# A change to a kernel

A Trainium2 kernel in raw Bass. Each change is traced through the code before it is run; then its result is given, and at the end why.

## The inputs

The reference program's inputs, by name, type and shape:

~~~text
L0_attn_hidden_states: float32 [1, 1024, 512]
L0_attn_Wq_a: float32 [512, 192]
L0_attn_q_a_ln_w: float32 [192]
L0_attn_Wq_b: float32 [192, 6144]
L0_attn_Wkv_a: float32 [512, 128]
L0_attn_kv_a_ln_w: float32 [64]
L0_attn_Wkv_b: float32 [64, 8192]
L0_attn_Wo: float32 [4096, 512]
L0_ffn_weight: float32 [512, 512]
L0_ffn_bias: float32 [512]
L0_ffn_lora_A: float32 [3, 16, 512]
L0_ffn_lora_B: float32 [3, 512, 16]
L0_ffn_lora_start_indices: int32 [4]
L1_attn_wq: float32 [512, 512]
L1_attn_bq: float32 [512]
L1_attn_wk: float32 [512, 128]
L1_attn_bk: float32 [128]
L1_attn_wv: float32 [512, 128]
L1_attn_bv: float32 [128]
L1_ffn_weight: float32 [512, 512]
L2_attn_w_q: float32 [512, 512]
L2_attn_w_k: float32 [512, 512]
L2_attn_w_v: float32 [512, 512]
L2_attn_w_o: float32 [512, 512]
L2_ffn_gate_w: float32 [1376, 512]
L2_ffn_up_w: float32 [1376, 512]
L2_ffn_down_w: float32 [512, 1376]
L2_ffn_gate_scale: float32 []
L2_ffn_up_scale: float32 []
L2_ffn_down_scale: float32 []
L3_attn_w_down: float32 [128, 512]
L3_attn_b_down: float32 [128]
L3_attn_w_up: float32 [512, 128]
L3_attn_b_up: float32 [512]
L3_attn_gate1: float32 []
L3_attn_hy_in_w: float32 [552, 128]
L3_attn_hy_conv_w: float32 [288, 1, 7]
L3_attn_hy_conv_b: float32 [288]
L3_attn_hy_dt_bias: float32 [4]
L3_attn_hy_A_log: float32 [4]
L3_attn_hy_D: float32 [4]
L3_attn_hy_fcD_w: float32 [4, 256]
L3_attn_hy_norm_w: float32 [256]
L3_attn_hy_out_w: float32 [128, 256]
L3_ffn_gate_w: float32 [8, 512]
L3_ffn_base_w: float32 [512, 512]
L3_ffn_base_b: float32 [512]
L3_ffn_lora_A: float32 [8, 16, 512]
L3_ffn_lora_B: float32 [8, 512, 16]
~~~

## The kernel

This version passes the check below. Parts that the changes do not touch are left out, as marked.

~~~python
from contextlib import ExitStack
import numpy as np
import concourse.bass as bass
from concourse import mybir
P = 128
T = 1024
NT = T // P
D = 512
KC = D // P
LN_EPS = 1e-5
ALU = mybir.AluOpType
ACT = mybir.ActivationFunctionType
# ... lines 13 to 19 left out
class Chip:
    def __init__(self, nc, ctx, consts):
        self.nc, self.ctx = nc, ctx
        self.consts = consts
        self.x = self.sb("x", [P, NT, D])
        self.f = self.sb("f", [P, NT, D])
        self.yT = self.sb("yT", [P, KC, T])
        self.ident = self.sb("ident", [P, P])
        self.neghalf = self.sb("neghalf", [P, 16])
        self.stats = self.sb("stats", [P, 2, NT, 6])
        self.moments = self.sb("moments", [P, 2, NT, 2])
        self.prepared = self.sb("prepared", [P, 2, 2, NT])
        self.applied = self.sb("applied", [P, 2, 2, NT])
        self.normed = False
        self.out = None
        self.ps = ctx.enter_context(nc.psum_tensor("ps", [P, 8, 512], F32))
        self.count = {}
        self.sems = {}
    def sb(self, name, shape, dt=F32):
        return self.ctx.enter_context(self.nc.sbuf_tensor(name, shape, dt))
    def sem(self, name):
        if name not in self.sems:
            self.sems[name] = self.ctx.enter_context(self.nc.semaphore(name))
            self.count[name] = 0
        return self.sems[name]
# ... lines 45 to 48 left out
        sem, base = self.sem(name), self.base(name)
# ... lines 50 to 70 left out
class Norms:
    GPSIMD_SUMS = (0, 1)
    def __init__(self, chip, residual, last, f_rows=None):
        self.chip, self.residual, self.last = chip, residual, last
        self.f_rows = f_rows
        self.passes = ([0] if residual else []) + ([] if last else [1])
        steps = [[(n, k - 2 * n * residual) for n in self.passes] for k in range(NT // 2 + 2)]
        self.steps = [[(n, p) for n, p in step if 0 <= p < NT // 2] for step in steps]
        self.order = [at for step in self.steps for at in step]
        self.base = {kind: chip.base("ln_" + kind)
                     for kind in ("stats", "prepared", "pow", "applied", "scaled", "added", "summed")}
        N = len(self.order)
        chip.spent(ln_stats=4 * N, ln_prepared=2 * N, ln_pow=N, ln_applied=N, ln_scaled=2 * N,
                   ln_added=len(self.GPSIMD_SUMS) * residual,
                   ln_summed=(NT // 2 - len(self.GPSIMD_SUMS)) * residual)
# ... lines 86 to 91 left out
        chip, nc = self.chip, self.chip.nc
# ... lines 93 to 117 left out
    def gpsimd(self, pool):
        chip, nc = self.chip, self.chip.nc
        s_prepared, s_pow, s_applied, s_scaled, s_added = (
            chip.sem("ln_" + n) for n in ("prepared", "pow", "applied", "scaled", "added"))
        def add(p):
# ... lines 123 to 138 left out
        chip, nc = self.chip, self.chip.nc
# ... lines 140 to 151 left out
        chip = self.chip
# ... lines 153 to 159 left out
    chip.normed = True
    f_rows = chip.sem("f_rows")
    norms = Norms(chip, True, chip.last, (f_rows, chip.base("f_rows")))
    chip.spent(f_rows=NT)
    return f_rows, norms
def renorm(chip, name, add_f, loads=None):
    nc, ps, f = chip.nc, chip.ps, chip.f
    norms = None if chip.normed else Norms(chip, bool(add_f), False)
    chip.normed = False
# ... lines 169 to 203 left out
    chip.spent(ln_turned=NT)
# ... lines 205 to 222 left out
def l0_ffn(chip, add_f, W, bias, A, B, starts, want):
    nc, ps, yT = chip.nc, chip.ps, chip.yT
# ... lines 225 to 227 left out
    s_m, s_low, s_lowT = (chip.sem("l0f_" + n) for n in ("mask", "low", "lowT"))
    with ExitStack() as mem:
# ... lines 230 to 237 left out
        lowT = mem.enter_context(nc.sbuf_tensor("l0f_lowT", [NA * R, T], F32))
# ... lines 239 to 293 left out
def l1_ffn(chip, add_f, W):
    nc, ps, yT = chip.nc, chip.ps, chip.yT
# ... lines 296 to 364 left out
def l2_ffn(chip, add_f, G, U, DN, gs, us, ds):
    nc, ps, yT = chip.nc, chip.ps, chip.yT
# ... lines 367 to 454 left out
def l3_attn(chip, add_f, WD, bd, WU, bu, gate, IN, conv_w, conv_b, Dh, FCD, norm_w, OUT):
    nc, ps, yT = chip.nc, chip.ps, chip.yT
    DIN, NH = 2 * P, 4
    s_pr, s_e = (chip.sem("l3a_" + n) for n in ("prepared", "gate_exp"))
    s_pe, s_act, s_dve, s_pool = (chip.sem("l3a_" + n) for n in ("pe_done", "act_done", "dve_done", "pool_done"))
    with ExitStack() as mem:
        def sb(name, shape, dt=F32):
            return mem.enter_context(nc.sbuf_tensor("l3a_" + name, shape, dt))
# ... lines 463 to 476 left out
        ones = sb("ones", [P, 2])
# ... lines 478 to 539 left out
        chip.spent(l3a_pe_done=2)
# ... lines 541 to 657 left out
def l3_ffn(chip, add_f, GT, W, bias, A, B, iota):
    nc, ps, yT = chip.nc, chip.ps, chip.yT
    E, R = 8, 16
    s_w, b_w = chip.shared("weights_loaded", 16 * 6)
    s_low, s_r, s_e, s_lw, s_t, s_lT = (
        chip.sem("l3f_" + n) for n in ("low", "route", "exp", "weighted", "turned", "lowT"))
    with ExitStack() as mem:
        def sb(name, shape, dt=F32):
            return mem.enter_context(nc.sbuf_tensor("l3f_" + name, shape, dt))
# ... lines 667 to 771 left out
HD = 16
HEADS = 32
GROUP = 4
# ... lines 775 to 780 left out
def rows_out(chip, name, W):
    nc, ps, f, yT = chip.nc, chip.ps, chip.f, chip.yT
    s_w, b_w = chip.shared("weights_loaded", 16)
    s_row, b_row = chip.shared("rows", NT)
    s_t, s_c = (chip.sem(name + n) for n in ("_out_turned", "_out_copied"))
# ... lines 786 to 825 left out
def split_qk(chip, name, mem, a, kv_heads, rope, add_f, q_parts, k_parts, wv, bv, vext):
    nc, ps, yT = chip.nc, chip.ps, chip.yT
    NV = kv_heads * HD
    def sb(n, shape, dt=F32):
        return mem.enter_context(nc.sbuf_tensor(f"{name}_{n}", shape, dt))
    wq, wk = sb("wq", [P, KC, D]), sb("wk", [P, KC, NV])
    if rope:
        cos, sin = sb("cos", [P, T]), sb("sin", [P, T])
# ... lines 834 to 836 left out
    part = sb("part", [P, 2, 3, T], BF16)
    rest = sb("rest", [P, 2, T])
    s_mm, s_part, s_lo = (chip.sem(f"{name}_{n}") for n in ("qk", "high_mid", "rest_low"))
# ... lines 840 to 857 left out
    tiles = [(u, i) for u, unit in enumerate(units) for i in range(len(unit[2]))]
# ... lines 859 to 871 left out
    renorm(chip, name, add_f, loads=loads)
# ... lines 873 to 972 left out
def attend(chip, name, mem, a, KH, SCALE, q_parts, k_parts, wv, bv, vext):
    nc, ps, f = chip.nc, chip.ps, chip.f
    def sb(n, shape, dt=F32):
        return mem.enter_context(nc.sbuf_tensor(f"{name}_{n}", shape, dt))
# ... lines 977 to 982 left out
    mx = sb("mx", [P, GROUP, NT, 2])
    mcol = sb("mcol", [P, 2, NT, GROUP // 2], BF16)
    mrow = sb("mrow", [GROUP // 2, 2, T], BF16)
# ... lines 986 to 996 left out
    O = ps[:, 4:6, :]
# ... lines 998 to 1025 left out
    with nc.Block() as block:
        @block.sync
        def _(sp):
            sp.dma_start(ident16[:], a["ident16"]).then_inc(s_c, 16)
            def load(g, par):
                row = 0
                for part, n in Q_RUNS:
                    src = q_parts[part, :, bass.ds(g * GROUP, GROUP), :].rearrange("r h t -> r (h t)")
                    sp.dma_start(q6[row:row + n * HD, par, :, :].rearrange("r h t -> r (h t)"),
                                 src.unsqueeze(0).broadcast_to([n, HD, GROUP * T])).then_inc(s_ld[par], 16)
                    row += n * HD
                row = 0
                for part, n in K_RUNS:
                    src = k_parts[part:part + n, :, bass.ds(g * KH, KH), :].rearrange("s r h t -> s r (h t)")
                    sp.dma_start(k6[row:row + n * HD, par, :, :].rearrange("r h t -> r (h t)"),
                                 src).then_inc(s_ld[par], 16)
                    row += n * HD
# ... lines 1043 to 1070 left out
        def _(pe):
            def max_chunk(g, par, turn, n, first=False):
                m, c = n // 2, n % 2
                hh, qt = m // NT, m % NT
                if n == 0:
                    pe.wait_ge(s_ld[par], turn * LOADS + LOADS)
                    if not first:
                        pe.wait_ge(s_mrow, g * 2)
                if m:
                    pe.wait_ge((s_red0, s_red1)[c], g * TILES + m)
                nc.tensor.matmul(MB[c], q6[0:ROWS, par, hh, qt * P:(qt + 1) * P],
                                 k6[0:ROWS, par, kh(hh), 512 * c:512 * c + 512],
                                 start=True, stop=True).then_inc(s_mm, 1)
# ... lines 1084 to 1097 left out
            def scores(g, par, s):
                j, hh = s // GROUP, s % GROUP
                if s in (0, 2):
                    pe.wait_ge(s_row[s // 2], g * 16 + 16)
                for c in range(2):
                    mm = nc.tensor.matmul(ST[s % 2][:, c, :], k6[:, par, kh(hh), j * P:(j + 1) * P],
                                          q6[:, par, hh, 512 * c:512 * c + 512], start=True, stop=True)
                mm.then_inc(s_st, 1)
# ... lines 1106 to 1119 left out
            def group(g, par, next_turn, first, last):
                after = (par + 1) % SLOTS
                def chunks(s, k):
                    for n in range(CHUNKS):
                        if not last and SLOT_OF[n] == (s, k):
                            if n == HALF_CHUNKS + TURN_LAG:
                                pe.wait_ge(s_mrow, g * 2 + 3)
                            max_chunk(g + 1, after, next_turn, n)
                            if n == HALF_CHUNKS + TURN_LAG - 1:
                                max_turn(g + 1, 0)
# ... lines 1130 to 1168 left out
        def _(act):
# ... lines 1170 to 1172 left out
            def o_out(g):
                act.wait_ge(s_pv, g * NT + NT)
                nc.scalar.copy(osb[:], O.rearrange("p b n -> p (b n)")).then_inc(s_oev, 1)
            def group(g, first, last):
                for s in range(STEPS):
                    act.wait_ge(s_st, g * STEPS + s + 1)
# ... lines 1179 to 1186 left out
            for i in range(2):
                if bv is None:
                    for t in range(4 * i, 4 * i + 4):
                        act.wait_ge(s_vmm, t + 1)
                        nc.scalar.copy(vext[:, t, :, 0:HD], v_rows(t)).then_inc(s_vout, 1)
# ... lines 1192 to 1198 left out
        def _(dve):
            def v_out(t):
                dve.wait_ge(s_vmm, t + 1)
                nc.vector.tensor_tensor(vext[:, t, :, 0:HD], v_rows(t), bv[:].rearrange("p (h e) -> p h e", e=HD),
                                        ALU.add).then_inc(s_vout, 1)
            def maxima(g, done=None, with_v=False):
                for n in range(CHUNKS):
# ... lines 1206 to 1208 left out
                    dve.wait_ge(s_mm, g * CHUNKS + n + 1)
# ... lines 1210 to 1213 left out
                    if n % HALF_CHUNKS == HALF_CHUNKS - 1:
# ... lines 1215 to 1217 left out
                        nc.vector.tensor_reduce(mcol[:, i, :, :].rearrange("p t h -> p h t"), mx[:, 2 * i:2 * i + 2], AX.X,
                                                ALU.max, negate=True).then_inc(s_neg, 1)
            def epilogue(g):
                dve.wait_ge(s_ot, g + 1)
                both = O.rearrange("p b (t h e) -> p (b t) h e", h=GROUP, e=2 * HD)
                nc.vector.reciprocal(rden[:], both[:, :, :, HD]).then_inc(s_rd, 1)
# ... lines 1224 to 1236 left out
MLA_HEADS = 32
Q_RANK, KV_RANK, NOPE, ROPE, VD = 192, 64, 128, 64, 128
HALF = ROPE // 2
PAIRS = MLA_HEADS // 2
RMS_EPS = 1e-6
MAX_CHUNKS = []
# ... lines 1243 to 1248 left out
NMAX = len(MAX_CHUNKS)
def l0_attn(chip, add_f, a):
    nc, ps = chip.nc, chip.ps
    flat = chip.f[:].rearrange("p t d -> p (t d)")
    qT0, qT1, kT = flat[:, 0:T], flat[:, T:2 * T], flat[:, 2 * T:3 * T]
    cext = flat[:, 3 * T:4 * T].rearrange("p (t e) -> p t e", t=NT)
    with ExitStack() as mem:
        k_high = mem.enter_context(nc.sbuf_tensor("l0a_k_high", [P, T], F32R))
        k_low = mem.enter_context(nc.sbuf_tensor("l0a_k_low", [P, T], F32R))
        wo = mem.enter_context(nc.sbuf_tensor("l0a_wo", [P, PAIRS, D], F32))
        o_dram = nc.dram_tensor("l0a_o", (PAIRS, P, T), F32).ap()
        s_in = [chip.sem(f"l0a_o_loaded{i}") for i in range(3)]
        s_stored = chip.sem("l0a_o_stored")
# ... lines 1262 to 1267 stand in the diff
                    parts.enter_context(nc.sbuf_tensor("l0a_" + n, [P, MLA_HEADS * ROPE], F32R))
                    for n in ("pe_high", "pe_low", "pe_rest"))
# ... lines 1270 to 1278 stand in the diff
        w_high = mem.enter_context(nc.sbuf_tensor("l0a_w_high", [P, 2, D], F32R))
        w_low = mem.enter_context(nc.sbuf_tensor("l0a_w_low", [P, 2, D], F32R))
        s_high, s_low, s_used = (chip.sem("l0a_" + n) for n in ("high_parts", "low_parts", "pair_used"))
        s_row, b_row = chip.shared("rows", NT)
        s_f, norms = stage_norms(chip)
        with nc.Block() as block:
            @block.sync
            def _(sp):
                for i in range(3, PAIRS):
                    sp.wait_ge(s_low, 2 * (i - 3) + 1)
                    if i == PAIRS - 1:
                        sp.wait_ge(s_stored, 16 * PAIRS)
                    sp.dma_start(o[:, i % 3, :], o_dram[i]).then_inc(s_in[i % 3], 16)
                norms.sync(sp)
            @block.tensor
            def _(pe):
                def product(t, i, last):
                    rows = slice(t * P, (t + 1) * P)
                    for k, (oo, ww) in enumerate(((o_high, w_high), (o_low, w_high), (o_high, w_low))):
                        mm = nc.tensor.matmul(ps[:, t, :], oo[:, i % 2, rows], ww[:, i % 2, :],
                                              start=i == 0 and k == 0, stop=last and k == 2)
                    return mm
                for i in range(PAIRS - 2):
                    pe.wait_ge(s_low, 2 * i + 2)
# ... lines 1303 to 1305 left out
                pe.wait_ge(s_low, 2 * PAIRS)
                for t in range(NT):
                    product(t, PAIRS - 2, False)
                    product(t, PAIRS - 1, True).then_inc(s_row, 1)
            @block.scalar
            def _(act):
                for i in range(PAIRS):
                    act.wait_ge(s_in[i % 3], 16 * (i // 3 + 1))
                    if i >= 2:
                        act.wait_ge(s_used, i - 1)
                    nc.scalar.copy(o_high[:, i % 2, :], o[:, i % 3, :]).then_inc(s_high, 1)
                    nc.scalar.copy(w_high[:, i % 2, :], wo[:, i, :]).then_inc(s_high, 1)
# ... lines 1318 to 1322 left out
            def _(dve):
                for i in range(PAIRS):
                    dve.wait_ge(s_high, 2 * i + 1)
                    nc.vector.tensor_tensor(o_low[:, i % 2, :], o[:, i % 3, :], o_high[:, i % 2, :],
                                            ALU.subtract).then_inc(s_low, 1)
                    dve.wait_ge(s_high, 2 * i + 2)
                    nc.vector.tensor_tensor(w_low[:, i % 2, :], wo[:, i, :], w_high[:, i % 2, :],
                                            ALU.subtract).then_inc(s_low, 1)
# ... lines 1331 to 1337 left out
def latents(chip, mem, add_f, a, qT0, qT1, kT, k_high, k_low, cext, pe_high, pe_low, pe_rest):
    nc, ps, yT = chip.nc, chip.ps, chip.yT
    NW = Q_RANK + KV_RANK + ROPE
    def sb(n, shape, dt=F32):
        return mem.enter_context(nc.sbuf_tensor("l0a_" + n, shape, dt))
# ... lines 1343 to 1345 left out
    cos, sin = sb("cos_t", [P, NT, HALF]), sb("sin_t", [P, NT, HALF])
# ... lines 1347 to 1352 left out
    s_pe_in, s_pe_high = (chip.sem("l0a_" + n) for n in ("pe_loaded", "pe_high_cast"))
    s_w, b_w = chip.shared("weights_loaded", 80)
    s_mm, s_sq, s_ms, s_rs, s_qn, s_kf, s_rt, s_z, s_t, s_c = (
        chip.sem("l0a_" + n) for n in ("latent", "squares", "mean", "rms", "qn", "kf", "rot", "pad",
# ... lines 1357 to 1370 left out
    with nc.Block() as block:
        @block.tensor
        def _(pe):
            pe.wait_ge(s_w, b_w + 80)
            for t in range(NT):
# ... lines 1376 to 1378 left out
                mm.then_inc(s_mm, 1)
# ... lines 1380 to 1388 left out
        def _(act):
            act.wait_ge(s_pe_in, 32)
            nc.scalar.copy(pe_high[:], pe0[:]).then_inc(s_pe_high, 1)
            nc.scalar.copy(pe_rest[0:64, :], pe1[:]).then_inc(s_pe_high, 1)
            for t in range(NT):
                act.wait_ge(s_mm, t + 1)
# ... lines 1395 to 1410 left out
            nc.scalar.copy(k_high[:], kT).then_inc(s_c, 1)
        @block.gpsimd
        def _(pool):
            nc.gpsimd.memset(qn[:, :, Q_RANK:2 * P], 0.0).then_inc(s_z, 1)
            nc.gpsimd.memset(cext[:, :, KV_RANK:P], 1.0).then_inc(s_z, 1)
# ... lines 1416 to 1419 left out
        def _(dve):
# ... lines 1421 to 1425 left out
            dve.wait_ge(s_mm, NT)
            dve.wait_ge(s_sq, 2 * NT)
            ra = ps[:, 0:NT, Q_RANK + KV_RANK:Q_RANK + KV_RANK + HALF]
            rb = ps[:, 0:NT, Q_RANK + KV_RANK + HALF:NW]
            for k, (x, y) in enumerate(((ra, cos), (rb, sin), (ra, sin), (rb, cos))):
                nc.vector.tensor_tensor(tmp[:, k], x, y[:], ALU.mult).then_inc(s_rt, 1)
            dve.wait_ge(s_rt, 4)
            nc.vector.tensor_tensor(kf[:, :, KV_RANK:KV_RANK + HALF], tmp[:, 0], tmp[:, 1], ALU.subtract).then_inc(s_kf, 1)
            nc.vector.tensor_tensor(kf[:, :, KV_RANK + HALF:P], tmp[:, 2], tmp[:, 3], ALU.add).then_inc(s_kf, 1)
            for k, n in enumerate((Q_RANK, KV_RANK)):
                nc.vector.tensor_scalar(ms[:, k, :], ss[:, k, :], 1.0 / n, RMS_EPS, ALU.mult, ALU.add).then_inc(s_ms, 1)
            dve.wait_ge(s_rs, 1)
            for t in range(NT):
                dve.wait_ge(s_qn, t + 1)
                nc.vector.scalar_tensor_tensor(out=kf[:, t, 0:KV_RANK], in0=ps[:, t, Q_RANK:Q_RANK + KV_RANK],
                                               scalar=rs[:, 1, t:t + 1], in1=wkv[:], op0=ALU.mult,
                                               op1=ALU.mult).then_inc(s_kf, 1)
            dve.wait_ge(s_kf, NT + 2)
            nc.vector.tensor_copy(cext[:, :, 0:KV_RANK], kf[:, :, 0:KV_RANK])
            dve.wait_ge(s_t, 3)
            nc.vector.tensor_copy(kT, ps[:, 4:6, :].rearrange("p b n -> p (b n)")).then_inc(s_k, 1)
# ... lines 1447 to 1467 stand in the diff
        return ps[:, 2 + 2 * (p % 2):4 + 2 * (p % 2), :]
    def wide(banks):
        return banks.rearrange("p b n -> p (b n)")
    def absorbed_at(p):
        return 4 * p if p else 1
    def vo_at(p):
        return 4 * p + (5 if p + 1 < PAIRS else 4)
    def high_at(p):
        return 6 * p + 4 if p else 5
    with nc.Block() as block:
        @block.sync
        def _(sp):
            def load(p):
                def ld(dst, src):
                    sp.dma_start(dst, src).then_inc(s_ld[p % SLOTS], 16)
                two = slice(2 * p, 2 * p + 2)
                ld(wqn[:, p % SLOTS], a["l0a_wqnT"][two].rearrange("h p r -> p h r"))
                ld(wk[:, p % SLOTS], a["l0a_wkT"][two].rearrange("h p r -> p h r"))
                ld(wv[:, p % SLOTS], a["l0a_wvT"][two].rearrange("h p r -> p h r"))
                ld(woh[:, p % SLOTS], a["l0a_wo"][two].rearrange("h p r -> p h r"))
# ... lines 1488 to 1511 stand in the diff
                s = p % SLOTS
                pe.wait_ge(s_ld[s], 64 * (p // SLOTS + 1))
                for i in range(2):
                    nc.tensor.matmul(AB[:, 64 * i:64 * i + 64], wqn[:, s, i, 0:P], wk[:, s, i, :], start=True, stop=True)
# ... lines 1516 to 1518 left out
            def project(banks, high, low, rest):
                for c in range(2):
# ... lines 1521 to 1524 left out
                    nc.tensor.matmul(banks[:, c, :], rest, n_high[:, 1, cut], start=False, stop=False)
                    mm = nc.tensor.matmul(banks[:, c, :], rest, n_low[:, 1, cut], start=False, stop=True)
# ... lines 1527 to 1529 left out
            pe.wait_ge(s_dve, 3)
            for p in range(PAIRS):
                s = p % SLOTS
                pair = slice(P * p, P * p + P)
                if p >= 2:
                    pe.wait_ge(s_act, 6 * p - 5)
                    pe.wait_ge(s_dve, 5 * p - 2)
                project(pe_banks(p), pe_high[:, pair], pe_low[:, pair], pe_rest[:, pair]).then_inc(s_pe, 1)
                pe.wait_ge(s_act, high_at(p))
                pe.wait_ge(s_dve, 5 * p + 5)
# ... lines 1540 to 1549 left out
        def _(act):
            def absorbed(p):
                act.wait_ge(s_pe, absorbed_at(p))
                nc.scalar.copy(ab_high[:], AB[:, 0:P]).then_inc(s_act, 1)
                nc.scalar.copy(ab_rest[0:64, :], AB[0:64, P:2 * P]).then_inc(s_act, 1)
            nc.scalar.copy(n_high[:, 0, :], qT0).then_inc(s_act, 1)
            for i in range(2):
                nc.scalar.copy(n_high[64 * i:64 * i + 64, 1, :], qT1[0:64, :]).then_inc(s_act, 1)
            absorbed(0)
            for p in range(PAIRS):
                act.wait_ge(s_pe, 4 * p + 2)
                if p >= 2:
                    act.wait_ge(s_pool, 2 * p - 2)
                raw = wide(pe_banks(p))
                for i in range(2):
# ... lines 1565 to 1579 stand in the diff
                nc.gpsimd.tensor_tensor(turned[0:64, b, :], turned[0:64, b, :], sin[0:64, :], ALU.mult).then_inc(s_pool, 1)
# ... lines 1581 to 1587 stand in the diff
            def absorbed(p):
                dve.wait_ge(s_act, high_at(p))
                nc.vector.tensor_tensor(ab_low[:], AB[:, 0:P], ab_high[:], ALU.subtract).then_inc(s_dve, 1)
                nc.vector.tensor_tensor(ab_rest[64:128, :], AB[0:64, P:2 * P], ab_rest[0:64, :],
                                        ALU.subtract).then_inc(s_dve, 1)
            dve.wait_ge(s_act, 1)
            nc.vector.tensor_tensor(n_low[:, 0, :], qT0, n_high[:, 0, :], ALU.subtract).then_inc(s_dve, 1)
            dve.wait_ge(s_act, 2)
            for i in range(2):
# ... lines 1597 to 1603 stand in the diff
                dve.wait_ge(s_pe, 4 * p + 2)
                if p >= 2:
                    dve.wait_ge(s_pool, 2 * p - 2)
                for i in range(2):
# ... lines 1608 to 1646 stand in the diff
        return ps[:, 6 + (par + n) % 2, :]
    def spans(j):
        return [(max(P * j, 512 * c), 512 * c + 512) for c in range(2) if P * j < 512 * c + 512]
# ... lines 1650 to 1659 stand in the diff
                sp.dma_start(o_dram[pair].rearrange("a p t -> p (a t)"), oT[:]).then_inc(s_ost, 16)
            def spread(h, done_pair=None):
                sp.wait_ge(s_os, h + 1)
                sp.dma_start(rows8[:], osum[KV_RANK:KV_RANK + 1, :]).then_inc(s_r8, 16)
                if done_pair is not None:
                    store_pair(bass.ds(done_pair, 1), h)
                sp.wait_ge(s_rd, h + 1)
# ... lines 1667 to 1674 stand in the diff
                load(i * 2 + 5, 1)
                spread(i * 2 + 1)
                load(i * 2 + 6, 0)
                spread(i * 2 + 2, i)
            load(NH - 1, 1)
            spread(NH - 5)
            for h in range(NH - 4, NH):
                spread(h, None if h % 2 else h // 2 - 1)
            sp.wait_ge(s_pl, NH * NT)
            sp.wait_ge(s_ost, 16 * (PAIRS - 1))
            for i in range(3):
                sp.dma_start(chip.yT[:, i, :], o_dram[i]).then_inc(s_in[i], 16)
# ... lines 1687 to 1697 stand in the diff
                    if not first:
                        pe.wait_ge(s_mrow, h)
                else:
                    pe.wait_ge(s_red, h * NMAX + n - 1)
                mm = nc.tensor.matmul(b[:, 0:width], q_high[:, par, qt * P:(qt + 1) * P],
                                      k_high[:, 512 * c:512 * c + width],
                                      start=True, stop=dg is None)
                if dg is not None:
                    mm = nc.tensor.matmul(b[:, dg:dg + P], unit[:], mask[:], start=False, stop=True)
                mm.then_inc(s_mm, 1)
# ... lines 1708 to 1717 stand in the diff
                    keys = slice(j * P, (j + 1) * P)
                    nc.tensor.matmul(out, k_high[:, keys], q_high[:, par, lo:hi], start=True, stop=False)
                    nc.tensor.matmul(out, k_high[:, keys], q_low[:, par, lo:hi], start=False, stop=False)
                    nc.tensor.matmul(out, k_low[:, keys], q_high[:, par, lo:hi], start=False, stop=False)
                    mm = nc.tensor.matmul(out, ones[:], mrow[:, par, lo:hi], start=False, stop=not diagonal)
                    if diagonal:
                        mm = nc.tensor.matmul(ST[j % 2][:, lo:lo + P], mask[:], unit[:], start=False, stop=True)
                mm.then_inc(s_st, 1)
            def pv(h, j):
                pe.wait_ge(s_ph, h * NT + j + 1)
                pe.wait_ge(s_pl, h * NT + j + 1)
                for lo, hi in spans(j):
                    for k, (cc, pp) in enumerate(((c_high, p_high), (c_low, p_high), (c_high, p_low))):
# ... lines 1731 to 1752 stand in the diff
                    if j == 1 and not first:
                        pe.wait_ge(s_os, h)
# ... lines 1755 to 1773 stand in the diff
            def head(h):
                for j in range(NT):
                    pool.wait_ge(s_ph, h * NT + j + 1)
                    nc.gpsimd.tensor_tensor(p_low[:, j % 4, P * j:T], prob[:, j % 4, P * j:T],
                                            p_high[:, j % 4, P * j:T], ALU.subtract).then_inc(s_pl, 1)
            with pool.Fori(0, NH) as h:
                head(h)
        @block.scalar
        def _(act):
            def cast(par, turn):
                act.wait_ge(s_q[par], turn * 16 + 16)
                nc.scalar.copy(q_high[:, par, :], q32[:, par, :]).then_inc(s_high, 1)
            def head(h, par, next_turn, first, second=False):
                for j in range(NT):
                    act.wait_ge(s_st, h * NT + j + 1)
                    if not (first and j < 4):
                        act.wait_ge(s_pl, h * NT + j - 3)
                    nc.scalar.activation(prob[:, j % 4, P * j:T], ST[j % 2][:, P * j:T], ACT.Exp,
                                         scale=SCALE).then_inc(s_exp, 1)
                    if j == 0 and not first:
                        if not second:
                            act.wait_ge(s_on, h - 1)
                        lift(h - 1)
                    act.wait_ge(s_exp, h * NT + j + 1)
                    if not (first and j < 4):
                        act.wait_ge(s_pv, h * NT + j - 3)
                    nc.scalar.copy(p_high[:, j % 4, P * j:T], prob[:, j % 4, P * j:T]).then_inc(s_ph, 1)
                if next_turn is not None:
                    cast(par, next_turn)
# ... lines 1803 to 1811 stand in the diff
                head(i * 2, 0, i + 1, False)
                head(i * 2 + 1, 1, i + 1, False)
            head(NH - 2, 0, None, False)
            head(NH - 1, 1, None, False)
            act.wait_ge(s_on, NH - 1)
            lift(NH - 1)
# ... lines 1818 to 1824 stand in the diff
                for n, (qt, c, width, _) in enumerate(MAX_CHUNKS):
                    if n == 6 and done is not None:
                        invert(done)
                    dve.wait_ge(s_mm, h * NMAX + n + 1)
                    nc.vector.tensor_reduce(mx[:, qt, c:c + 1], bank(par, n)[:, 0:width], AX.X,
                                            ALU.max).then_inc(s_red, 1)
                dve.wait_ge(s_red, h * NMAX + NMAX)
                nc.vector.tensor_reduce(mcol[:, 0:NT], mx[:], AX.X, ALU.max, negate=True).then_inc(s_neg, 1)
                dve.wait_ge(s_mt, h + 1)
                nc.vector.tensor_tensor(mrow[0:NT, par, :].rearrange("r (t q) -> r t q", t=NT),
                                        bank(par, NMAX)[0:NT, 0:P].unsqueeze(1).broadcast_to([NT, NT, P]), diag[:],
                                        ALU.mult).then_inc(s_mrow, 1)
            def invert(h):
                dve.wait_ge(s_r8, h * 16 + 16)
                nc.vector.reciprocal(recip8[:], rows8[:]).then_inc(s_rd, 1)
            def finish(h, par, pair, stored=True):
                dve.wait_ge(s_rb, h * 16 + 16)
                if par == 0 and stored:
# ... lines 1843 to 1864 stand in the diff
            finish(0, 0, 0, stored=False)
            rest(3, 1)
            prepare(3, 1, 1)
            finish(1, 1, 0)
            with dve.Fori(1, NH // 2 - 1) as i:
                rest(i * 2 + 2, 0)
                prepare(i * 2 + 2, 0, i * 2)
                finish(i * 2, 0, i)
                rest(i * 2 + 3, 1)
                prepare(i * 2 + 3, 1, i * 2 + 1)
                finish(i * 2 + 1, 1, i)
            for h in (NH - 2, NH - 1):
                invert(h)
                finish(h, h % 2, NH // 2 - 1)
def program(nc, a, out):
    with ExitStack() as ctx:
        chip = Chip(nc, ctx, a)
        chip.out = out
# ... lines 1883 to 1910 left out
def kernel(**inputs):
# ... lines 1912 to 1943 left out
    if "L1_attn" in LAYERS:
        p = "L1_attn_"
        cos, sin = _rope_tables(HD, T)
# ... lines 1947 to 1955 left out
    if "L0_attn" in LAYERS:
# ... lines 1957 to 1961 left out
        cos, sin = _rope_tables(ROPE, T)
# ... lines 1963 to 1965 left out
        h.update(l0a_wa=_np.concatenate([g[p + "Wq_a"], wkva[:, :KV_RANK], wkva[:, KV_RANK:][:, turn]], 1),
# ... lines 1967 to 1970 left out
                 l0a_mask=_np.triu(_np.full((P, P), -1e30), 1).astype(_ml.bfloat16),
                 l0a_diag=_np.repeat(_np.eye(NT, dtype=_np.float32)[:, :, None], P, 2),
# ... lines 1973 to 1986 left out
~~~

## The check

Each version is built for the chip and then run in the instruction-level simulator with its race detector on. The run must end, and the outputs must be finite and agree with the reference within bounds. A version can fail by a data race, a semaphore race, a deadlock, NaN or inf, wrong values, a read of memory that it has not written, or a refusal by the build. The simulator fills memory that was never written with NaN and refuses most reads of bytes that still belong to an earlier tile.

## Change 1, to the kernel above

~~~diff
--- before.py
+++ after.py
@@ -1262,6 +1262,7 @@
         q_dram = nc.dram_tensor("l0a_q", (MLA_HEADS, P, T), F32).ap()
         with ExitStack() as both:
             q32 = both.enter_context(nc.sbuf_tensor("l0a_q32", [P, 2, T], F32))
+            h = HeadTiles(nc, both)
             s_q = [chip.sem(f"l0a_q_loaded{i}") for i in range(2)]
             with ExitStack() as parts:
                 pe_high, pe_low, pe_rest = (
@@ -1270,9 +1271,9 @@
                 with ExitStack() as temp:
                     latents(chip, temp, add_f, a, qT0, qT1, kT, k_high, k_low, cext, pe_high, pe_low, pe_rest)
                 with ExitStack() as temp:
-                    mla_queries(chip, temp, a, qT0, qT1, pe_high, pe_low, pe_rest, q_dram, wo, q32, s_q)
+                    mla_queries(chip, temp, a, qT0, qT1, pe_high, pe_low, pe_rest, q_dram, wo, q32, s_q, h, cext)
             with ExitStack() as temp:
-                mla_heads(chip, temp, a, k_high, k_low, cext, q_dram, q32, s_q, o_dram, s_in, s_stored)
+                mla_heads(chip, temp, h, k_high, k_low, q_dram, q32, s_q, o_dram, s_in, s_stored)
         o = chip.yT
         o_high = mem.enter_context(nc.sbuf_tensor("l0a_o_high", [P, 2, T], F32R))
         o_low = mem.enter_context(nc.sbuf_tensor("l0a_o_low", [P, 2, T], F32R))
@@ -1447,21 +1448,36 @@
             dve.wait_ge(s_k, 1)
             dve.wait_ge(s_c, 1)
             nc.vector.tensor_tensor(k_low[:], kT, k_high[:], ALU.subtract)
-def mla_queries(chip, mem, a, qT0, qT1, pe_high, pe_low, pe_rest, q_dram, wo, q32, s_q):
+class HeadTiles:
+    CV = KV_RANK + 2
+    def __init__(self, nc, mem):
+        def sb(n, shape, dt=F32):
+            return mem.enter_context(nc.sbuf_tensor("l0a_" + n, shape, dt))
+        self.q_high, self.q_low = sb("q_high", [P, 2, T], F32R), sb("q_low", [P, 2, T], F32R)
+        self.unit, self.mask, self.ones = sb("unit", [P, P], F32R), sb("mask", [P, P], F32R), sb("ones", [P, P], F32R)
+        self.c_high, self.c_low = sb("c_high", [P, NT, self.CV], F32R), sb("c_low", [P, NT, self.CV], F32R)
+        self.mrow = sb("mrow", [P, 2, T], F32R)
+        self.mx, self.mcol = sb("mx", [P, NT, 2]), sb("mcol0", [P, P])
+        self.diag = sb("diag", [NT, NT, P])
+        self.mask16 = sb("mask16", [P, P], BF16)
+def mla_queries(chip, mem, a, qT0, qT1, pe_high, pe_low, pe_rest, q_dram, wo, q32, s_q, heads, cext):
     nc, ps = chip.nc, chip.ps
     def sb(n, shape, dt=F32):
         return mem.enter_context(nc.sbuf_tensor("l0q_" + n, shape, dt))
     SLOTS = 3
-    cos, sin = sb("cos", [P, T]), sb("sin", [P, T])
+    spare = chip.f[:].rearrange("p t d -> p (t d)")
+    cos, sin = spare[:, 2 * T:3 * T], sb("sin", [P, T])
     n_high, n_low = sb("n_high", [P, 2, T], F32R), sb("n_low", [P, 2, T], F32R)
     wqn, wk = sb("wqnT", [P, SLOTS, 2, Q_RANK]), sb("wkT", [P, SLOTS, 2, KV_RANK])
     wv, woh = sb("wvT", [P, SLOTS, 2, KV_RANK]), sb("woh", [P, SLOTS, 2, D])
     ab_high, ab_low, ab_rest = sb("ab_high", [P, P], F32R), sb("ab_low", [P, P], F32R), sb("ab_rest", [P, P], F32R)
-    q_lat, q_pe = sb("q_lat", [P, 2, T]), sb("q_pe", [P, 2, T])
-    straight, turned = sb("straight", [P, 2, T]), sb("turned", [P, 2, T])
+    q_lat = spare[:, 0:2 * T].rearrange("p (b t) -> p b t", b=2)
+    q_pe = sb("q_pe", [P, 2, T])
+    straight, turned = chip.yT[:, 0:2, :], chip.yT[:, 2:4, :]
     s_ld = [chip.sem(f"l0q_weights{i}") for i in range(SLOTS)]
     s_st = [chip.sem(f"l0q_stored{i}") for i in range(2)]
-    s_c = chip.sem("l0q_tables")
+    s_c, s_hq = chip.sem("l0q_tables"), chip.sem("l0q_heads_high")
+    LATE = 8
     s_pe, s_act, s_dve, s_pool = (chip.sem("l0q_" + n) for n in ("products", "act_done", "dve_done", "rotated"))
     LAT, AB, VO = ps[:, 0:2, :], ps[:, 6, :], ps[:, 7, :]
     def pe_banks(p):
@@ -1488,24 +1504,30 @@
             def store(p):
                 two = q_dram[2 * p:2 * p + 2]
                 sp.wait_ge(s_act, 6 * p + 8)
-                sp.dma_start(two[:, 0:KV_RANK, :], q_lat[:, p % 2, :]).then_inc(s_st[p % 2], 16)
+                for i in range(2):
+                    sp.dma_start(two[i, 0:KV_RANK, :], q_lat[64 * i:64 * i + 64, p % 2, :]).then_inc(s_st[p % 2], 16)
                 sp.wait_ge(s_pool, 2 * p + 2)
-                sp.dma_start(two[:, KV_RANK:P, :], q_pe[:, p % 2, :]).then_inc(s_st[p % 2], 16)
+                for i in range(2):
+                    sp.dma_start(two[i, KV_RANK:P, :], q_pe[64 * i:64 * i + 64, p % 2, :]).then_inc(s_st[p % 2], 16)
             load(0)
             for i in range(2):
                 sp.dma_start(cos[64 * i:64 * i + 64, :], a["l0a_cosT"]).then_inc(s_c, 16)
                 sp.dma_start(sin[64 * i:64 * i + 64, :], a["l0a_sinT"]).then_inc(s_c, 16)
             load(1)
             load(2)
+            sp.dma_start(heads.mask16[:], a["l0a_mask"]).then_inc(s_c, 16)
+            sp.dma_start(heads.diag[:], a["l0a_diag"]).then_inc(s_c, 16)
             for p in range(PAIRS):
                 store(p)
+                if p == 2:
+                    sp.wait_ge(s_st[0], 64)
+                    for i in range(2):
+                        sp.dma_start(q32[:, i, :], q_dram[i]).then_inc(s_q[i], 16)
                 if p + SLOTS < PAIRS:
                     sp.wait_ge(s_pe, vo_at(p))
                     load(p + SLOTS)
-            sp.wait_ge(s_st[0], 32 * (PAIRS // 2))
-            sp.wait_ge(s_st[1], 32 * (PAIRS // 2))
             for i in range(2):
-                sp.dma_start(q32[:, i, :], q_dram[i]).then_inc(s_q[i], 16)
+                sp.wait_ge(s_st[i], 64 * (PAIRS // 2))
         @block.tensor
         def _(pe):
             def absorb(p):
@@ -1565,15 +1587,25 @@
                     nc.scalar.copy(turned[32 * i:32 * i + 32, p % 2, :], raw[32 - 32 * i:64 - 32 * i, :]).then_inc(s_act, 1)
                 act.wait_ge(s_pe, 4 * p + 3)
                 if p >= 2:
-                    act.wait_ge(s_st[p % 2], 32 * (p // 2))
+                    act.wait_ge(s_st[p % 2], 64 * (p // 2))
                 nc.scalar.copy(q_lat[:, p % 2, :], wide(LAT)).then_inc(s_act, 1)
                 if p + 1 < PAIRS:
                     absorbed(p + 1)
                 act.wait_ge(s_pe, vo_at(p))
                 nc.scalar.copy(wo[:, p, :], VO).then_inc(s_act, 1)
+                if p in (LATE, LATE + 1):
+                    i = p - LATE
+                    act.wait_ge(s_q[i], 16)
+                    nc.scalar.copy(heads.q_high[:, i, :], q32[:, i, :]).then_inc(s_hq, 1)
+                if p == LATE + 2:
+                    nc.scalar.copy(heads.c_high[:], cext[:, :, 0:heads.CV]).then_inc(s_hq, 1)
         @block.gpsimd
         def _(pool):
-            pool.wait_ge(s_c, 64)
+            nc.gpsimd.memset(heads.mrow[:].bitcast(F32), 0.0)
+            nc.gpsimd.memset(heads.ones[:].bitcast(F32), 1.0)
+            nc.gpsimd.memset(heads.mcol[:], 0.0)
+            nc.gpsimd.memset(heads.mx[:, 0:4, 1], -3.0e38)
+            pool.wait_ge(s_c, 96)
             for p in range(PAIRS):
                 b = p % 2
                 pool.wait_ge(s_act, 6 * p + 7)
@@ -1581,7 +1613,7 @@
                 pool.wait_ge(s_pool, 2 * p + 1)
                 pool.wait_ge(s_dve, 5 * p + 8)
                 if p >= 2:
-                    pool.wait_ge(s_st[b], 32 * (p // 2))
+                    pool.wait_ge(s_st[b], 64 * (p // 2))
                 nc.gpsimd.tensor_tensor(q_pe[:, b, :], straight[:, b, :], turned[:, b, :], ALU.add).then_inc(s_pool, 1)
         @block.vector
         def _(dve):
@@ -1597,7 +1629,7 @@
                 nc.vector.tensor_tensor(n_low[64 * i:64 * i + 64, 1, :], qT1[0:64, :], n_high[0:64, 1, :],
                                         ALU.subtract).then_inc(s_dve, 1)
             absorbed(0)
-            dve.wait_ge(s_c, 64)
+            dve.wait_ge(s_c, 96)
             for p in range(PAIRS):
                 b = p % 2
                 raw = wide(pe_banks(p))
@@ -1608,39 +1640,42 @@
                     nc.vector.tensor_tensor(turned[64 + 32 * i:96 + 32 * i, b, :], raw[96 - 32 * i:128 - 32 * i, :],
                                             sin[64 + 32 * i:96 + 32 * i, :], ALU.mult).then_inc(s_dve, 1)
                 dve.wait_ge(s_act, 6 * p + 7)
-                nc.vector.tensor_tensor(straight[:, b, :], raw, cos[:], ALU.mult).then_inc(s_dve, 1)
+                nc.vector.tensor_tensor(straight[:, b, :], raw, cos, ALU.mult).then_inc(s_dve, 1)
                 if p + 1 < PAIRS:
                     absorbed(p + 1)
-def mla_heads(chip, mem, a, k_high, k_low, cext, q_dram, q32, s_q, o_dram, s_in, s_ost):
+                if p in (LATE + 1, LATE + 2):
+                    i = p - LATE - 1
+                    dve.wait_ge(s_hq, i + 1)
+                    nc.vector.tensor_tensor(heads.q_low[:, i, :], q32[:, i, :], heads.q_high[:, i, :], ALU.subtract)
+                if p == LATE + 3:
+                    dve.wait_ge(s_hq, 3)
+                    nc.vector.tensor_tensor(heads.c_low[:], cext[:, :, 0:heads.CV], heads.c_high[:], ALU.subtract)
+                    nc.vector.tensor_copy(heads.unit[:], chip.ident[:])
+                    nc.vector.tensor_copy(heads.mask[:], heads.mask16[:])
+def mla_heads(chip, mem, tiles, k_high, k_low, q_dram, q32, s_q, o_dram, s_in, s_ost):
     nc, ps = chip.nc, chip.ps
     prob = chip.yT
-    CV = KV_RANK + 2
+    CV = tiles.CV
+    q_high, q_low, c_high, c_low = tiles.q_high, tiles.q_low, tiles.c_high, tiles.c_low
+    unit, mask, ones, mrow, mx, mcol, diag = (tiles.unit, tiles.mask, tiles.ones, tiles.mrow, tiles.mx, tiles.mcol,
+                                              tiles.diag)
     SCALE = float(NOPE + ROPE) ** -0.5
     def sb(n, shape, dt=F32):
         return mem.enter_context(nc.sbuf_tensor("l0a_" + n, shape, dt))
     rbc = sb("recip_rows", [KV_RANK, T])
-    diag = sb("diag", [NT, NT, P])
-    zero = sb("zero", [P, T])
-    mask16 = sb("mask16", [P, P], BF16)
-    unit, mask, ones = sb("unit", [P, P], F32R), sb("mask", [P, P], F32R), sb("ones", [P, P], F32R)
-    q_high, q_low = sb("q_high", [P, 2, T], F32R), sb("q_low", [P, 2, T], F32R)
     p_high, p_low = sb("p_high", [P, 4, T], F32R), sb("p_low", [P, 4, T], F32R)
-    c_high, c_low = sb("c_high", [P, NT, CV], F32R), sb("c_low", [P, NT, CV], F32R)
     oT = sb("o_pair", [P, T])
-    mx, mcol = sb("mx", [P, NT, 2]), sb("mcol0", [P, P])
-    mrow = sb("mrow", [P, 2, T], F32R)
     osum = sb("osum", [KV_RANK + 1, T])
     rows8, recip8 = sb("rows8", [P, NT]), sb("recip8", [P, NT])
     recip_row = nc.dram_tensor("l0a_recip_row", (T,), F32).ap()
-    (s_c, s_one, s_high, s_mm, s_red, s_neg, s_mt, s_mrow,
+    (s_high, s_mm, s_red, s_neg, s_mt, s_mrow,
      s_low, s_st, s_exp, s_pv, s_os, s_r8, s_rd, s_rst, s_rb, s_on) = (chip.sem("l0h_" + n) for n in (
-         "consts", "ones", "q_high",
+         "q_high",
          "max_scores", "reduced", "negated", "max_turned", "max_rows", "q_low", "scores", "exps", "pv", "o_out", "sums_spread", "recip", "recip_stored",
          "recip_loaded", "o_done"))
     ST = [ps[:, 0:2, :].rearrange("p b n -> p (b n)"), ps[:, 2:4, :].rearrange("p b n -> p (b n)")]
     O = ps[:, 4:6, :].rearrange("p b n -> p (b n)")
     s_ph, s_pl = (chip.sem("l0h_" + n) for n in ("exps_high", "exps_low"))
-    s_ch, s_cl = chip.sem("l0h_latent_high"), chip.sem("l0h_latent_low")
     NH = MLA_HEADS
     OV = O[0:CV, :]
     def bank(par, n):
@@ -1650,10 +1685,9 @@
     with nc.Block() as block:
         @block.sync
         def _(sp):
-            sp.dma_start(mask16[:], a["l0a_mask"]).then_inc(s_c, 16)
-            sp.dma_start(diag[:], a["l0a_diag"]).then_inc(s_c, 16)
-            def load(n, par):
-                sp.wait_ge(s_low, n - 1)
+            def load(n, par, early=False):
+                if not early:
+                    sp.wait_ge(s_low, n - 3)
                 sp.dma_start(q32[:, par, :], q_dram[bass.ds(n, 1)].rearrange("h p t -> p (h t)")).then_inc(s_q[par], 16)
             def store_pair(pair, heads):
                 sp.wait_ge(s_on, heads)
@@ -1667,8 +1701,8 @@
                 sp.dma_start(recip_row.rearrange("(p c) -> p c", p=P), recip8[:]).then_inc(s_rst, 16)
                 sp.wait_ge(s_rst, h * 16 + 16)
                 sp.dma_start(rbc[:], recip_row.partition_broadcast(KV_RANK)).then_inc(s_rb, 16)
-            load(2, 0)
-            load(3, 1)
+            load(2, 0, True)
+            load(3, 1, True)
             load(4, 0)
             spread(0)
             with sp.Fori(0, NH // 2 - 3) as i:
@@ -1687,11 +1721,12 @@
             store_pair(bass.ds(PAIRS - 1, 1), NH)
         @block.tensor
         def _(pe):
-            def max_chunk(h, par, n, first=False):
+            def max_chunk(h, par, n, first=False, ready=False):
                 b = bank(par, n)
                 qt, c, width, dg = MAX_CHUNKS[n]
                 if n == 0:
-                    pe.wait_ge(s_high, h + 1)
+                    if not ready:
+                        pe.wait_ge(s_high, h - 1)
                     if not first:
                         pe.wait_ge(s_red, h * NMAX)
                 elif n == 1:
@@ -1708,10 +1743,11 @@
             def max_turn(h, par):
                 pe.wait_ge(s_neg, h + 1)
                 nc.tensor.transpose(bank(par, NMAX)[:, 0:P], mcol[:], chip.ident[:]).then_inc(s_mt, 1)
-            def scores(h, par, j):
+            def scores(h, par, j, ready=False):
                 if j == 0:
                     pe.wait_ge(s_mrow, h + 1)
-                    pe.wait_ge(s_low, h + 1)
+                    if not ready:
+                        pe.wait_ge(s_low, h - 1)
                 for lo, hi in spans(j):
                     out = ST[j % 2][:, lo:hi]
                     diagonal = lo == P * j
@@ -1731,22 +1767,28 @@
                         mm = nc.tensor.matmul(OV[:, lo:hi], cc[:, j, :], pp[:, j % 4, lo:hi], start=j == 0 and k == 0,
                                               stop=k == 2 and j == (3 if hi == 512 else NT - 1))
                 mm.then_inc(s_pv, 1)
-            PLAN = [(0, 1, 2, 3), (3, 4, 5, 6), (6, 7, 8, 9), (9, 11, 12, 12)] + [(NMAX,) * 4] * 4
-            TURN_STEP = 4
-            def head(h, par, first, last):
+            PLAN = [(3, 4, 5, 6), (6, 7, 8, 9), (9, 10, 11, 12)] + [(NMAX,) * 4] * 4
+            AHEAD = 3
+            TURN_STEP = 3
+            def head(h, par, first=False, last=False, no_second=False):
                 def chunks(j, part):
-                    if not last:
+                    if j < NT - 1 and not last:
                         for n in range(PLAN[j][part], PLAN[j][part + 1]):
                             max_chunk(h + 1, 1 - par, n)
+                    if j == NT - 1 and not no_second:
+                        max_chunk(h + 2, par, part)
                 for j in range(NT):
-                    chunks(j, 0)
+                    if j < NT - 1:
+                        chunks(j, 0)
                     if j == 0 and not first:
                         pv(h - 1, NT - 1)
                     pe.wait_ge(s_exp, h * NT + j + 1)
                     if j + 2 < NT:
                         scores(h, par, j + 2)
                     elif not last:
-                        scores(h + 1, 1 - par, j + 2 - NT)
+                        scores(h + 1, 1 - par, j + 2 - NT, ready=first)
+                    if j == NT - 1:
+                        chunks(j, 0)
                     chunks(j, 1)
                     if j == TURN_STEP and not last:
                         max_turn(h + 1, 1 - par)
@@ -1755,19 +1797,20 @@
                     if j:
                         pv(h, j - 1)
                     chunks(j, 2)
-            pe.wait_ge(s_c, 32)
-            pe.wait_ge(s_one, 8)
-            pe.wait_ge(s_cl, 1)
             for n in range(NMAX):
-                max_chunk(0, 0, n, True)
+                max_chunk(0, 0, n, True, True)
             max_turn(0, 0)
-            scores(0, 0, 0)
-            scores(0, 0, 1)
-            head(0, 0, True, False)
-            with pe.Fori(0, NH // 2 - 1) as i:
-                head(i * 2 + 1, 1, False, False)
-                head(i * 2 + 2, 0, False, False)
-            head(NH - 1, 1, False, True)
+            for n in range(AHEAD):
+                max_chunk(1, 1, n, False, True)
+            scores(0, 0, 0, True)
+            scores(0, 0, 1, True)
+            head(0, 0, first=True)
+            with pe.Fori(0, NH // 2 - 2) as i:
+                head(i * 2 + 1, 1)
+                head(i * 2 + 2, 0)
+            head(NH - 3, 1)
+            head(NH - 2, 0, no_second=True)
+            head(NH - 1, 1, last=True, no_second=True)
             pv(NH - 1, NT - 1)
         @block.gpsimd
         def _(pool):
@@ -1803,9 +1846,6 @@
             def lift(h):
                 act.wait_ge(s_pv, h * NT + NT)
                 nc.scalar.copy(osum[:], O[0:KV_RANK + 1, :]).then_inc(s_os, 1)
-            cast(0, 0)
-            cast(1, 0)
-            nc.scalar.copy(c_high[:], cext[:, :, 0:CV]).then_inc(s_ch, 1)
             head(0, 0, 1, True)
             head(1, 1, 1, False, second=True)
             with act.Fori(1, NH // 2 - 1) as i:
@@ -1818,7 +1858,7 @@
         @block.vector
         def _(dve):
             def rest(n, par):
-                dve.wait_ge(s_high, n + 1)
+                dve.wait_ge(s_high, n - 1)
                 nc.vector.tensor_tensor(q_low[:, par, :], q32[:, par, :], q_high[:, par, :],
                                         ALU.subtract).then_inc(s_low, 1)
             def prepare(h, par, done=None):
@@ -1843,22 +1883,7 @@
                     dve.wait_ge(s_ost, pair * 16)
                 nc.vector.tensor_tensor(oT[64 * par:64 * par + 64, :],
                                         osum[0:KV_RANK, :], rbc[:], ALU.mult).then_inc(s_on, 1)
-            nc.vector.memset(zero[:], 0.0).then_inc(s_one, 1)
-            nc.vector.memset(mcol[:], 0.0).then_inc(s_one, 1)
-            nc.vector.memset(mx[:, 0:4, 1], -3.0e38).then_inc(s_one, 1)
-            dve.wait_ge(s_one, 3)
-            for par in range(2):
-                nc.vector.tensor_copy(mrow[:, par, :], zero[:]).then_inc(s_one, 1)
-            nc.vector.tensor_scalar(ones[:], zero[:, 0:P], 1.0, None, ALU.add).then_inc(s_one, 1)
-            nc.vector.tensor_copy(unit[:], chip.ident[:]).then_inc(s_one, 1)
-            dve.wait_ge(s_c, 32)
-            nc.vector.tensor_copy(mask[:], mask16[:]).then_inc(s_one, 1)
-            dve.wait_ge(s_one, 8)
-            dve.wait_ge(s_ch, 1)
-            nc.vector.tensor_tensor(c_low[:], cext[:, :, 0:CV], c_high[:], ALU.subtract).then_inc(s_cl, 1)
-            rest(0, 0)
             prepare(0, 0)
-            rest(1, 1)
             prepare(1, 1)
             rest(2, 0)
             prepare(2, 0, 0)
~~~

### Trace

1. Hunks in order.
- l0_attn: `HeadTiles` is allocated in `both`, before `parts`. The signatures of `mla_queries` and `mla_heads` change.
- HeadTiles: q_high, q_low, unit, mask, ones, c_high, c_low, mrow, mx, mcol, diag, mask16.
- mla_queries aliases: cos is f[2T:3T], q_lat is f[0:2T], straight and turned are yT[0:2] and yT[2:4]. `s_hq` and `LATE = 8` are new.
- SP: each store becomes four DMAs. mask16 and diag loads move here. q32 loads move to p == 2.
- ACT, Pool and DVE: s_st thresholds go from 32 to 64 and s_c from 64 to 96. Casts, memsets and low parts of the first heads are added.
- mla_heads: that setup is removed, and s_high and s_low thresholds drop by two.
- PE in mla_heads: new PLAN, `AHEAD = 3`, `TURN_STEP = 3`, three chunks of head h+2 issued in head h, tail heads peeled.

2. Space in mla_queries, bytes per partition.
- Chip: 3·16384 + 512 + 64 + 384 + 3·128 = 50496.
- k_high and k_low 8192, wo 32768, q32 8192: 99648.
- HeadTiles: 16384 + 1536 + 4224 + 8192 + 64 + 512 + 4096 + 256 = 35264, giving 134912.
- pe parts 24576: 159488.
- Temp: sin 4096, n parts 16384, wqn 4608, wk and wv 3072, woh 12288, ab 1536, q_pe 8192, which is 50176. The total is 209664.
- The Trainium skill's SBUF page leaves about 208 KiB, so about 3,200 remain. The latents temp has about 53,300 available, but its list is partly left out, so that total cannot be formed. The visible shapes do not suggest an overflow.

3. Does q_lat overwrite qT0 or qT1 while they are read? q_lat is f[0:2T], exactly both. ACT writes slot 0 first after `act.wait_ge(s_pe, 4 * p + 3)`, at 3. s_pe reaches 2 only after the projection, which stands behind `pe.wait_ge(s_dve, 3)`. Those three increments are the n_low subtractions, the last readers of qT0 and qT1 on DVE. ACT's own n_high reads are covered by s_act >= 5 on PE. The line `pe.wait_ge(s_dve, 3)` closes this.

4. cos over kT: its last reader is the k_low subtract in the latents block. That carries no increment, so the end of the Block must order it. cext lies at 3T:4T and stays intact. yT was the latent matmuls' input, whose completion DVE waited for with `dve.wait_ge(s_mm, NT)` in that block. mla_heads takes yT as prob in a later block.

5. Store counts. Four DMAs add 64 to s_st[p % 2]. At p = 2 ACT waits 64, at p = 15 it waits 448, and the final wait is 512 = 64·8. Can store(2) help meet `sp.wait_ge(s_st[0], 64)`? store(2) first waits s_act >= 20, the q_lat copy of p = 2, which itself waited s_st[0] >= 64. All of store(0) has therefore landed, and heads 0 and 1 both come from pair 0. Pool's wait of 64 at p = 2 is met by the same store(0). No mixed increments.

6. The slices: `two[i, 0:KV_RANK, :]` is [64, T] from q_lat[64i:64i+64], and the rope half is the same shape. They match.

7. Early casts. At p = 8 ACT waits s_q[0] >= 16, issued by SP at p = 2, and raises s_hq to 1. p = 9 gives 2, p = 10 gives 3. DVE waits 1 at p = 9, 2 at p = 10, 3 at p = 11. Could this cycle? ACT p = 8 needs s_pe 37, and the PE work for it needs DVE values already produced before the end of DVE's p = 9. There is no ring. s_act and s_dve keep 6 and 5 increments per pair, since the new work raises only s_hq or nothing.

8. First writers of each moved tile: mrow, ones, mcol and mx[:, 0:4, 1] by Pool; unit and mask by DVE, the latter after s_c >= 96 (four tables, mask16, diag); c_high and c_low at p = 10 and 11. cext columns 64 and 65 were set to 1.0 in latents. Every reader is in the next Block. None of the memsets touches PSUM.

9. Are `memset(heads.mrow[:].bitcast(F32), 0.0)` and the one for ones legal? The matmul reads F32R bytes that an F32 write produced, where the old code wrote them through an F32R output. 0.0 and 1.0 lose nothing in rounding, so values are right. Whether a builder check wants an F32R producer, the Trainium skill does not say. This stays a residual risk.

10. Counts in mla_heads. The first cast is head 2, at the end of ACT head 0, so head n has s_high = n-1, matching `pe.wait_ge(s_high, h - 1)` and rest's n-1. s_low for n is n-1. load(4) waits s_low >= 1, rest(2), the last reader of slot 0. Loads 2 and 3 overwrite q32 whose readers ended in the prior Block. cast waits s_q >= 32 at turn 1: 16 earlier plus 16 from load(2). Total casts 30, and head 31's chunk waits 30.

11. Chunks. NMAX is not shown; PLAN and the causal shape give 12. Before head 0: head 0's chunks 0-11, turn, then head 1's 0, 1, 2 with waits s_red 12, s_mrow 1, s_red 13. Head 0 then issues 3-11 over j = 0..2, turns at j = 3, and issues (2, 0..2) at j = 7. A middle head 5: head 6's 3-11, turn, then head 7's 0-2. Head 29 issues 30's rest and 31's first three; head 30 issues 31's 3-11; head 31 issues none. s_mm order stays monotone.

12. Banks. Turn of head h+1 uses bank(1 - par, 12), par being that of head h; chunk 1 of h+2 lands there and waits s_mrow. Chunk 0 uses the bank of chunk 11 and waits s_red (h+2)·12. Both are ordered.

13. Is q_high[par] overwritten too early, or waited for in a ring? cast(h+2) follows exp(h, 7), after all scores of h. At j = 7 PE waits s_high >= h+1. ACT needs s_exp, s_pv >= 8h+4 (pv(h, 3), issued at j = 4), and load(h+2), which stands after spread(h-3). Chunk 2 needs DVE past finish(h-1), whose spread needs lift(h-1), done at j = 0, and invert(h-1) inside prepare(h+1). In prepare(h+2), invert(h) needs lift(h), reached by pv(h, 7) at j = 0 of the next head, after chunk 3 alone. No cycle.

14. mrow, q_low: scores(1) in head 0 skip s_low through `ready=first`, and q_low[1] came from the prior Block. scores(2) wait s_low >= 1.

15. Weighing: no race, count error or cycle was found. The riskiest new access is q_lat over qT0 and qT1, closed by `pe.wait_ge(s_dve, 3)`. Left over are the F32R bitcast memsets and the margin of about 3,200 bytes, both of which would surface as a build refusal. A pass is the forecast.

Verdict before the run: it passes the check (chance of passing: 73 in 100).

### Result

The version passed the check. It also gave the right result on a Trainium2 chip.

## Why change 1 passed

A near version failed with a semaphore race:

~~~text
SemaphoreRace: Pool (I-1302) waits for semaphore $135 l0q_tables >= 64, which can be met by SP (I-406) (incremented it to 16), SP (I-407) (incremented it to 32), SP (I-408) (incremented it to 48), SP (I-409) (incremented it to 64) and also by SP (I-408) (incremented it to 48), SP (I-409) (incremented it to 64), SP (I-418) (incremented it to 80), SP (I-419) (incremented it to 96): on hardware the wait may pass after either.
~~~

From that version to this one:

~~~diff
--- before.py
+++ after.py
@@ -1606,5 +1606,5 @@
             nc.gpsimd.memset(heads.mcol[:], 0.0)
             nc.gpsimd.memset(heads.mx[:, 0:4, 1], -3.0e38)
-            pool.wait_ge(s_c, 64)
+            pool.wait_ge(s_c, 96)
             for p in range(PAIRS):
                 b = p % 2
@@ -1630,5 +1630,5 @@
                                         ALU.subtract).then_inc(s_dve, 1)
             absorbed(0)
-            dve.wait_ge(s_c, 64)
+            dve.wait_ge(s_c, 96)
             for p in range(PAIRS):
                 b = p % 2
@@ -1651,5 +1651,4 @@
                     dve.wait_ge(s_hq, 3)
                     nc.vector.tensor_tensor(heads.c_low[:], cext[:, :, 0:heads.CV], heads.c_high[:], ALU.subtract)
-                    dve.wait_ge(s_c, 96)
                     nc.vector.tensor_copy(heads.unit[:], chip.ident[:])
                     nc.vector.tensor_copy(heads.mask[:], heads.mask16[:])
~~~

The closest call was the shared table semaphore. `s_c` now counts six DMAs: four cos and sin loads, then `mask16` and `diag`, 96 in all. Nothing makes SP wait between the fourth and the fifth, so all six can be in flight together.

In the near version Pool waited for 64. Its message lists two sets that meet that wait: I-406 to I-409, or increments that include I-418 and I-419, the ones that take the count to 80 and 96. The DMA page gives the hardware reason: each DMA's 16 is made of separate engine completions, so later DMAs can fill a count while an earlier one is unfinished. Pool could then multiply by a `sin` not yet loaded.

`pool.wait_ge(s_c, 96)` and `dve.wait_ge(s_c, 96)` ask for the full total, which only all six completions can give. DVE's old wait for 64 had the same shape; the message names only Pool. The later wait for 96 became redundant. In the kernel before the change only four DMAs used `s_c` there, so 64 was the full total and was safe.

The aliasing of `q_lat` over `qT0` and `qT1` is held by `pe.wait_ge(s_dve, 3)` ahead of the first projection.

The trace in hindsight. The forecast was right, but no step weighs the deciding place: step 8 counts "s_c >= 96 (four tables, mask16, diag)" only for the mask, and step 1 merely lists "64 to 96".

Step 8 is too wide at "Every reader is in the next Block": DVE reads `heads.c_high` and `heads.mask16` in the same Block. Those reads are ordered by `dve.wait_ge(s_hq, 3)` and `dve.wait_ge(s_c, 96)`.

Step 13 holds at "after chunk 3 alone": `PLAN[0]` is (3, 4, 5, 6), so at j = 0 `chunks(j, 0)` issues only n = 3 before `pv(h - 1, NT - 1)`. Chunks 0 to 2 were issued at j = 7 of the head before.

Steps 2 and 11 rest on left-out lines (the latents list; NMAX taken as 12). The pass settles the bitcast memsets of step 9 and the space doubt.

To carry over. When a change adds DMAs to a semaphore that others already wait on, with no wait between old and new, check that every such wait asks for the new total, since a partial count can be met by the later DMAs.
